# A change to a kernel

A Trainium2 kernel in raw Bass. Each change is traced through the code before it is run; then its result is given, and at the end why.

## The inputs

From the reference program:

~~~python
kernel_name = 'mk_perceiver_d1_seqx_r4_7b1e54'
~~~

The reference program's inputs, by name, type and shape:

~~~text
x: float32 [32, 32, 256]
ctx_1024: float32 [32, 257, 256]
mask_1x1xSxS2_ik1: int32 [1, 1, 32, 257]
L0_xattn_Wq: float32 [256, 256]
L0_xattn_bq: float32 [256]
L0_xattn_Wk: float32 [256, 256]
L0_xattn_bk: float32 [256]
L0_xattn_Wv: float32 [256, 256]
L0_xattn_bv: float32 [256]
L0_xattn_Wo: float32 [256, 256]
L0_xattn_bo: float32 [256]
L0_attn_W_Q: float32 [256, 256]
L0_attn_W_K: float32 [256, 256]
L0_attn_W_V: float32 [256, 256]
L0_attn_W_O: float32 [256, 256]
L0_ffn_router_w: float32 [256, 8]
L0_ffn_w0_kernel: float32 [8, 256, 1368]
L0_ffn_w1_kernel: float32 [8, 256, 1368]
L0_ffn_wo_kernel: float32 [8, 1368, 256]
~~~

## The kernel

This version passes the check below. Parts that the changes do not touch are left out, as marked.

~~~python
from contextlib import ExitStack
import concourse.bass as bass
from concourse import mybir
F32 = mybir.dt.float32
F32R = mybir.dt.float32r
I32 = mybir.dt.int32
ALU = mybir.AluOpType
ACT = mybir.ActivationFunctionType
X = mybir.AxisListType.X
P = 128
B, S, D = 32, 32, 256
SC = 257
NH, DH = 16, 16
KH = D // P
BT = P // S
TT = B // BT
HG = P // S
G = NH // HG
E, CAP = 8, 32
# ... lines 20 to 22 left out
WF = 3
SP_ = SL // P
EPS = 1e-5
# ... lines 26 to 28 left out
MASKED = -1e20
HP = 2
NC_ = 128 + 128 + 16 + 8 + 8 + 128 + HP + 8 + 256
EARLY = 5
PICK, PLACE = 8, 5
def constants():
    import numpy as np
    p = np.arange(P)
    ident = np.eye(P)
    before = (p[:, None] < p[None, :])
# ... lines 39 to 44 left out
    slot = np.broadcast_to(np.arange(E * CAP) - E * CAP, (P, E * CAP))
    parts = [ident, before, np.repeat(cos, 2, 1), sin, -sin, np.tile(causal, (1, BT)), block, expert, slot]
    table = np.concatenate([np.asarray(t, np.float32) for t in parts], 1)
# ... lines 48 to 52 left out
def program(nc, stack, x, ctx_in, mask, weights, xbq, xbk, xbv, xbo, router, w0, w1, wo, table, out):
    def sb(name, shape, dt=F32, scope=stack):
        return scope.enter_context(nc.sbuf_tensor(name, shape, dt))
    def f(ap):
        return ap.bitcast(F32)
    tab = sb("tab", [P, NC_])
# ... lines 59 to 62 left out
    ident, before = column(P), column(P)
# ... lines 64 to 66 left out
    half = sb("half", [P, TT])
    zero = sb("zero", [P, E])
    WT_hi = sb("WT_hi", [P, 8, KH, D], F32R)
    WT_lo = sb("WT_lo", [P, 8, KH, D], F32R)
    x_sb = sb("x_sb", [P, TT, D])
    last_prob = sb("last_prob", [P, TT, NH, 2])
# ... lines 73 to 86 stand in the diff
    early = ExitStack()
    mask_i = sb("mask_i", [P, SC], I32, early)
    mask_add = sb("mask_add", [P, SC], scope=early)
    QT = sb("QT", [P, KH, TT * P], scope=early)
# ... lines 91 to 107 stand in the diff
    ctxT_lo = sb("ctxT_lo", [P, 2, KH, 2 * P], F32R, early)
    KT = sb("KT", [P, 2, KH, SC + 1], scope=early)
    Qb = sb("Qb", [P, 2, KH, HP, S], scope=early)
    Sc = sb("Sc", [P, 2, G, SC + 1], scope=early)
    Pr = sb("Pr", [P, 2, G, SC + 1], scope=early)
# ... lines 113 to 118 left out
    ln_bn = {w: sb("ln_bn" + w, [P, 6], scope=early) for w in "bc"}
    ln_mv = {w: sb("ln_mv" + w, [P, 2], scope=early) for w in "bc"}
# ... lines 121 to 127 stand in the diff
    qTb = sb("qTb", [P, KH, BT, HP, S], scope=early)
    sc2 = sb("sc2", [P, G, BT, S], scope=early)
    pr2 = sb("pr2", [P, G, BT, S], scope=early)
# ... lines 131 to 135 left out
    both_ = sb("both", [P, 2, EARLY, E], scope=early)
# ... lines 137 to 142 left out
    Vm = sb("Vm", [P, 2, NH // HP, 6 * DH], scope=early)
    PTd = sb("PTd", [P, G, HG, BT, S], scope=early)
# ... lines 145 to 153 left out
    Y = sb("Y", [P, TT, 2, D])
    fin = sb("fin", [P, 4, D])
# ... lines 156 to 162 stand in the diff
        p_ready p_inv p_normed v_zero pt_made pt0_ready pt1_ready o_made
        a_last a_lT_made a_lT a_sum a_oT_hi a_oT_lo a_wo_made a_x1
# ... lines 165 to 171 left out
    sm = {n: stack.enter_context(nc.semaphore(n)) for n in names}
    x_in = [stack.enter_context(nc.semaphore(f"x_in{i}")) for i in range(TT // 2)]
    w_in = [stack.enter_context(nc.semaphore(f"w_in{i}")) for i in range(8)]
    stats_moved = [stack.enter_context(nc.semaphore(f"stats_moved{i}")) for i in range(2)]
    ctx_in_sem = [stack.enter_context(nc.semaphore(f"ctx_in{i}")) for i in range(4)]
# ... lines 177 to 179 left out
        return min(P, HF - t * P)
    def product3(pe, dst, a_hi, a_lo, b_hi, b_lo, first, last):
# ... lines 182 to 195 stand in the diff
        for c, (t0, t1) in enumerate(CH):
            if t == t0:
                eng.wait_ge(raw_in[c], 16 * RAW_DMAS[c] * (e + 1))
    def exists(n, count):
        return not isinstance(n, int) or 0 <= n < count
# ... lines 201 to 206 left out
    def halves(ap):
        return ap.rearrange("p (k n) -> p k n", k=KH)
# ... lines 209 to 218 left out
    def inputs_of(t):
        return (bk[0], bk[1]) if t % 2 else (bk[5], bk[2])
    crossed_T = bk[7][:, D:2 * D]
    def spare(t):
        at_ = SC + 1 if not isinstance(t, int) or t < TT - 2 else 2 * P if t == TT - 2 else 3 * P
        return bank[:, 0:G, at_:at_ + P]
# ... lines 225 to 230 stand in the diff
        def run(eng):
            for j in range(3):
                step(j)
            with eng.Fori(3, TT - 1) as j:
# ... lines 235 to 237 left out
    def wait_freed(eng, name, half_, n, ring):
        eng.wait_ge(sm[name], max(NT * half_ + n - ring + 1, 0) + 1)
    ALL = E * HT
    def place(m):
        return divmod(m, NT)
# ... lines 243 to 264 stand in the diff
                dst = bias_raw[KH * i:KH * i + KH, :].rearrange("c (r x) -> c r x", r=HG)
# ... lines 266 to 278 stand in the diff
            sp.wait_ge(sm["p_normed"], b + 1)
            t = b // BT if isinstance(b, int) else (b - r) // BT
# ... lines 281 to 302 stand in the diff
            for c, (t0, t1) in enumerate(CH):
                if not first:
                    for s in ("split_act", "split_dve", "split_pool"):
                        sp.wait_ge(sm[s], HT * (e - 1) + t1 + 1)
                a, z = t0 * P, min(t1 * P, HF)
                for n, w in enumerate((w0, w1)):
                    src = w[bass.ds(e, 1), :, a:z] if not first else w[e:e + 1, :, a:z]
                    sp.dma_start(raw01[:, n, :, a:z], src.rearrange("a (k p) n -> p (a k) n", p=P)).then_inc(raw_in[c], 16)
                full = z // P * P
                src = wo[bass.ds(e, 1), a:full, :] if not first else wo[e:e + 1, a:full, :]
                sp.dma_start(raw2[:, t0:full // P, :], src.rearrange("a (t p) n -> p (a t) n", p=P)).then_inc(raw_in[c], 16)
                if full < z:
                    src = wo[bass.ds(e, 1), full:z, :] if not first else wo[e:e + 1, full:z, :]
                    sp.dma_start(raw2[0:z - full, HT - 1, :], src.rearrange("a p n -> p (a n)")).then_inc(raw_in[c], 16)
        sp.wait_ge(sm["o_made"], B)
        for moved in stats_moved:
            sp.wait_ge(moved, 16 * HG * B // 2)
# ... lines 320 to 323 left out
        for j in range(TT):
            sp.wait_ge(sm["fin_done"], j + 1)
            sp.dma_start(out_v[:, j, :], fin[:, j % 4, :]).then_inc(sm["out_done"], 16)
        sp.wait_ge(sm["out_done"], 16 * TT)
# ... lines 328 to 335 stand in the diff
                last = pe.transpose(dst[:, 0:3 * KH], bias_raw[:, :], ident[0:3 * KH, 0:3 * KH])
            elif kind == "w":
                pe.wait_ge(w_in[i], weight_in(i))
                for k in range(KH):
                    for o in range(KH):
# ... lines 341 to 359 stand in the diff
                    last = pe.transpose(dst[:, k * B:(k + 1) * B], last_raw[:, k * P:(k + 1) * P], ident[0:B, 0:B])
            elif kind == "kl":
                pe.wait_ge(sm["first_act"], n)
                pe.wait_ge(sm["first_dve"], sum(by_dve[:n]))
                for t in range(KH):
                    for k in range(KH):
                        last = product3(pe, dst[:, t * B:(t + 1) * B], WT_hi[:, 1, k, t * P:(t + 1) * P],
# ... lines 367 to 378 stand in the diff
            pe.wait_ge(ctx_in_sem[r], landed)
            if beyond(b, 4):
                pe.wait_ge(sm["pt1_ready"], b - 3)
            elif b > 0:
# ... lines 383 to 388 left out
            last.then_inc(sm["ctx_turned"], 1)
# ... lines 390 to 402 left out
        def values(b, r):
            if not exists(b, B):
                return
            pe.wait_ge(sm["k_ready"], b + 1)
            for t in range(2):
                for k in range(KH):
                    last = product3(pe, bk[5][:, t * D:(t + 1) * D], ctxT_hi[:, r % 2, k, t * P:(t + 1) * P],
                                    ctxT_lo[:, r % 2, k, t * P:(t + 1) * P], WT_hi[:, 2, k, :], WT_lo[:, 2, k, :],
                                    k == 0, k == KH - 1)
            last.then_inc(sm["v_made"], 1)
# ... lines 413 to 428 left out
        def turn_probs(b, r, t):
# ... lines 430 to 436 left out
            else:
                turned = min(b + 4, B) if isinstance(b, int) else b + 4
# ... lines 439 to 443 left out
            for g in range(G):
                dst = spare(0)[:, g, :] if t == 0 else bk[4][:, g * P:(g + 1) * P]
                last = pe.transpose(dst, Pr[:, r % 2, g, t * P:(t + 1) * P], ident)
            last.then_inc(sm["pt_made"], 1)
        def outputs(b, r, t):
# ... lines 449 to 455 left out
            if isinstance(b, int) and b == 0:
                pe.wait_ge(sm["w_lo"], 4)
# ... lines 458 to 471 left out
        def turn_weight(i):
            pe.wait_ge(w_in[i], weight_in(i))
            if i >= WF + 2:
                pe.wait_ge(sm["w_lo"], i - WF - 1)
            for k in range(KH):
                for o in range(KH):
                    last = pe.transpose(bk[(6, 7)[(i - WF) % 2]][:, k * D + o * P:k * D + (o + 1) * P],
                                        w_raw[:, i, o, k * P:(k + 1) * P], ident)
            last.then_inc(sm["w_made"], 1)
        def turn_last(t):
            if not exists(t, TT):
# ... lines 483 to 489 stand in the diff
                pe.wait_ge(sm["b_kT"], t)
                pe.wait_ge(sm["b_qT"], t)
            for k in range(KH):
                last = pe.transpose(last_at(t)[:, k * P:(k + 1) * P], Ot[:, k * P:(k + 1) * P], ident)
# ... lines 494 to 595 left out
        def turn_router(t):
# ... lines 597 to 599 left out
            for k in range(KH):
                last = pe.transpose(back(t)[:, k * P:(k + 1) * P], y2[:, k * P:(k + 1) * P], ident)
            last.then_inc(sm["c_yT_made"], 1)
        def logits(t):
            if not exists(t, TT):
                return
            pe.wait_ge(sm["c_yT"], t + 1)
# ... lines 607 to 620 stand in the diff
                elif u == 1:
                    scores(j - 2)
                elif u == 3:
# ... lines 624 to 629 stand in the diff
                outputs(b - 2, (u - 2) % 4, j - 3 if u < 3 else -1)
                if u > 0:
# ... lines 632 to 643 left out
                    turn_router(j - 3)
                elif u == 1:
# ... lines 646 to 654 stand in the diff
            n = (t1 - t0) * E
# ... lines 656 to 768 left out
        for t in range(TT):
            for k in range(2):
                last = pe.matmul(bk[t][:, 0:D], CT[:, t, k, :], Y[:, t, k, :], start=k == 0, stop=k == 1)
# ... lines 772 to 796 stand in the diff
            ac.activation(WT_hi[:, i, :, :], halves(bk[(6, 7)[(i - WF) % 2]]), ACT.Copy).then_inc(sm["w_hi"], 1)
        def split_ctx(b, r):
            if not exists(b, B):
                return
            ac.wait_ge(sm["ctx_turned"], b + 1)
            if beyond(b, 2):
                ac.wait_ge(sm["v_made"], b - 1)
            ac.activation(ctxT_hi[:, r % 2, :, :], halves(bk[4]), ACT.Copy).then_inc(sm["ctx_hi"], 1)
        def keep_keys(b, r):
# ... lines 806 to 810 left out
            for t in range(KH):
                last = ac.activation(KT[:, r % 2, t, 0:2 * P], bk[5][:, t * D:(t + 1) * D], ACT.Identity,
                                     bias=bk_col[:, t:t + 1])
            last.then_inc(sm["k_ready"], 1)
        def keep_values(b, r):
            if not exists(b, B):
                return
            ac.wait_ge(sm["v_made"], b + 1)
            if beyond(b, 4):
                ac.wait_ge(sm["o_made"], b - 3)
            else:
                ac.wait_ge(sm["v_zero"], 1)
            dst = V[:, r].rearrange("p t m x -> p (t m) x").rearrange("p m (a d) -> p m a d", d=DH)[:, :, 0::2, :]
            ac.activation(dst, bk[5].rearrange("p (m a d) -> p m a d", a=HP, d=DH), ACT.Copy).then_inc(sm["v_ready"], 1)
        def exps(b, r, gs):
            if not exists(b, B):
                return
            for g in gs:
                ac.wait_ge(sm["s_read"], 4 * b + g + 1)
                if g == 0 and beyond(b, 2):
                    ac.wait_ge(sm["pt_made"], 2 * b - 2)
                    ac.wait_ge(stats_moved[r % 2], 8 * HG * (b - r % 2))
# ... lines 833 to 868 left out
        def keep_self_values(t):
            if exists(t, TT):
                ac.wait_ge(sm["diag_zero"], 1)
# ... lines 872 to 898 left out
        def spread_probs(t):
            if not exists(t, TT):
                return
            ac.wait_ge(sm["diag_zero"], 1)
# ... lines 903 to 905 left out
            for b in range(2):
# ... lines 907 to 919 stand in the diff
                    split_norm(j - 1)
                exps(b, u, (0,))
                if u == 2:
# ... lines 923 to 928 stand in the diff
                    spread_probs(j - 2)
# ... lines 930 to 935 left out
                if u == 1:
                    self_exp(j - 2)
# ... lines 938 to 948 stand in the diff
                return
# ... lines 950 to 956 left out
        def keep_expert(half_, q):
            ac.wait_ge(sm["y_made"], done(half_, HT * q + HT - 1))
            for g in range(2):
                dst = Y[q * CAP:(q + 1) * CAP, g::4, one(half_), :].rearrange("p h a n -> p (h a) n")
# ... lines 961 to 1011 left out
        for m in range(ALL):
# ... lines 1013 to 1016 left out
            ac.activation(act[0:w, m % RH, :], bk[m % RH][0:w, 0:SL], ACT.Gelu_apprx_tanh).then_inc(sm["gelu_done"], 1)
# ... lines 1018 to 1020 left out
            ac.activation(hid_hi[0:w, m % RW, :], hid[0:w, m % RH, :], ACT.Copy).then_inc(sm["hhi_done"], 1)
# ... lines 1022 to 1024 left out
    @block_.vector
    def _(ve):
# ... lines 1027 to 1069 stand in the diff
              .then_inc(sm["w_lo"], 1)
        def split_ctx(b, r):
# ... lines 1072 to 1078 left out
        def maxima(b, r, pair, t):
# ... lines 1080 to 1084 left out
            for q in range(2):
# ... lines 1086 to 1089 left out
                ve.tensor_tensor_reduce(Sc[:, r % 2, g, 0:SC], bk[g][:, 0:SC], mask_add[:, :], -0.25, 3e38,
                                        ALU.add, ALU.min, nmax[:, r % 2, g:g + 1]).then_inc(sm["s_read"], 1)
        def invert_sums(b, r):
# ... lines 1093 to 1098 left out
            ve.reciprocal(rinv[:, r % 2, :], Pr[:, r % 2, :, SC]).then_inc(sm["p_inv"], 1)
        def keep_probs(b, r):
# ... lines 1101 to 1105 left out
            ve.tensor_copy(PT[:, r % 2, 1, :, :], bk[4].rearrange("p (g n) -> p g n", g=G)).then_inc(sm["pt1_ready"], 1)
# ... lines 1107 to 1121 left out
        def add_and_norm(t, who, part):
            if not exists(t, TT):
                return
            made, src, dst = ("a_wo_made", front(t), y1) if who == "b" else ("b_wo_made", back(t), y2)
# ... lines 1126 to 1156 left out
        def rotate(t):
# ... lines 1158 to 1163 left out
            turned = qk[:, :].rearrange("p (h d) -> p h d", d=DH)
# ... lines 1165 to 1237 left out
        def choose_early(c):
# ... lines 1239 to 1244 left out
            src = (share, rest)[c]
# ... lines 1246 to 1273 left out
        def choose(t):
            ve.wait_ge(sm["r_neg"], t - EARLY + 1)
            first, last = lowest[:, 0, one(t)], lowest[:, 1, one(t)]
# ... lines 1277 to 1287 left out
            ve.tensor_scalar(tile_of(chosen[:, 1], t), expert_no, last, None, ALU.is_equal).then_inc(sm["r_chosen"], 1)
# ... lines 1289 to 1291 left out
        def slots_of(t):
# ... lines 1293 to 1303 left out
            both = lambda a: a[:, :, one(t)].rearrange("p c a -> p (c a)")
# ... lines 1305 to 1308 left out
        def weigh(t):
            follow_ = (lambda n, ins: follow(t, n, ins)) if t >= EARLY else (lambda n, ins: step_on(ins))
            if t > 0:
                ve.wait_ge(sm["r_weighed"], t)
            ve.tensor_scalar(second[:, :], slot_no, slot_of[:, 1, one(t)], gate[:, 1, one(t)], ALU.is_equal, ALU.mult)
# ... lines 1314 to 1321 stand in the diff
                b = 4 * j + u
                invert_sums(b - 1, (u - 1) % 4)
# ... lines 1324 to 1331 left out
                elif u == 2:
                    split_cross(j - 1)
                    add_probs(j - 2)
                elif u == 3:
# ... lines 1336 to 1341 stand in the diff
                if u == 1:
                    shift_scores(j - 2)
                elif u == 2:
# ... lines 1345 to 1348 left out
                elif u == 3:
                    rotate(j - 1)
# ... lines 1351 to 1356 stand in the diff
        pipeline(step)(ve)
        def disperse(t):
# ... lines 1359 to 1361 left out
            ve.tensor_scalar(disp[:, t % 2, :], C_all[:, t, :], 0.0, None, ALU.not_equal).then_inc(sm["r_disp"], 1)
        def normalise_last():
            ve.wait_ge(sm["p_inv"], B)
            r = (B - 1) % 2
            ve.tensor_tensor(Pr[:, r, :, 0:SC], Pr[:, r, :, 0:SC], rinv[:, r, :].unsqueeze(2).broadcast_to([P, G, SC]),
                             ALU.mult).then_inc(sm["p_normed"], 1)
        def add_rotated(t):
            ve.wait_ge(sm["b_sin"], t + 1)
            ve.tensor_tensor(qk[:, :], qk[:, :], qk_s[:, :, :].rearrange("p h d -> p (h d)"), ALU.add).then_inc(sm["b_rope"], 1)
# ... lines 1371 to 1445 left out
        def keep_expert(half_, q):
            ve.wait_ge(sm["y_made"], done(half_, HT * q + HT - 1))
            for g in range(2, 4):
                dst = Y[q * CAP:(q + 1) * CAP, g::4, one(half_), :].rearrange("p h a n -> p (h a) n")
# ... lines 1450 to 1473 left out
        for j in range(TT):
            ve.wait_ge(sm["comb_made"], j + 1)
            if j >= 4:
                ve.wait_ge(sm["out_done"], 16 * 4)
# ... lines 1478 to 1493 stand in the diff
            if beyond(b, 2):
                po.wait_ge(sm["s_made"], b - 1)
            for_b = slice(b * S, (b + 1) * S) if isinstance(b, int) else bass.ds(b * S, S)
            po.tensor_tensor(Qb[:, r % 2, :, :, :], QT[:, :, for_b].unsqueeze(2).broadcast_to([P, KH, HP, S]),
                             block.unsqueeze(1).unsqueeze(3).broadcast_to([P, KH, HP, S]), ALU.mult)\
              .then_inc(sm["qb_ready"], 1)
            po.tensor_copy(KT[:, r % 2, :, 2 * P:SC], KLT[:, :, one(b)]).then_inc(sm["kl_ready"], 1)
        def by_head(ap):
            return ap.rearrange("p (h d) -> p h d", d=DH)
        def finish_cross(t):
# ... lines 1504 to 1507 left out
            if isinstance(t, int) and t == 0:
                po.wait_ge(sm["vl_in"], 16 * TT)
            for moved in stats_moved:
                po.wait_ge(moved, 8 * HG * (BT * t + BT))
            prob = last_prob[:, one(t), :, 0].rearrange("p a h -> p (a h)")
            po.tensor_tensor(by_head(Ot[:, :]), by_head(tile_of(VL_all, t)), prob.unsqueeze(2).broadcast_to([P, NH, DH]),
                             ALU.mult).then_inc(sm["a_last"], 1)
        def normalise(b, r):
# ... lines 1516 to 1518 left out
            po.tensor_tensor(Pr[:, r % 2, :, 0:SC], Pr[:, r % 2, :, 0:SC], rinv[:, r % 2, :].unsqueeze(2).broadcast_to([P, G, SC]),
                             ALU.mult).then_inc(sm["p_normed"], 1)
        def rotate(t):
# ... lines 1522 to 1525 left out
            po.tensor_tensor(qk[:, :], qk[:, :], qk_s[:, :, :].rearrange("p h d -> p (h d)"), ALU.add).then_inc(sm["b_rope"], 1)
        def scale_probs(t):
# ... lines 1528 to 1531 left out
            po.tensor_tensor(probs, probs, inv2[:, :].unsqueeze(2).broadcast_to([P, NH, S]), ALU.mult).then_inc(sm["b_pn"], 1)
        def power(t, who):
# ... lines 1534 to 1536 left out
            po.tensor_tensor(ln_r[who][:, :], ln_mv[who][:, 1:2], half[:, 0:1], ALU.pow).then_inc(sm[who + "_r"], 1)
        def keep_normed(t):
# ... lines 1539 to 1541 left out
            po.sem_inc(sm["turns_po"], 1)
            po.tensor_copy(tile_of(y_hi, t), y2[:, :]).then_inc(sm["c_rounded"], 1)
# ... lines 1544 to 1556 stand in the diff
                elif u == 2:
                    scale_probs(j - 2)
                    power(j - 1, "b")
                elif u == 3:
# ... lines 1561 to 1605 left out
~~~

## The check

Each version is built for the chip and then run in the instruction-level simulator with its race detector on. The run must end, and the outputs must be finite and agree with the reference within bounds. A version can fail by a data race, a semaphore race, a deadlock, NaN or inf, wrong values, a read of memory that it has not written, or a refusal by the build. The simulator fills memory that was never written with NaN and refuses most reads of bytes that still belong to an earlier tile.

## Change 1, to the kernel above

~~~diff
--- before.py
+++ after.py
@@ -73,14 +73,33 @@
     crossed = ExitStack()
     VL_all = sb("VL_all", [P, TT, D], scope=crossed)
     crossed.close()
-    y_hi, y_lo = sb("y_hi", [P, TT, D], F32R), sb("y_lo", [P, TT, D], F32R)
+    y_hi = sb("y_hi", [P, TT, D], F32R)
+    turned = ExitStack()
+    xnT_hi = [sb("xnT_hi0", [P, KH, TT // 2 * P], F32R, turned)]
+    xnT_lo = [sb("xnT_lo0", [P, KH, TT // 2 * P], F32R, turned)]
+    turned.close()
+    y_lo = sb("y_lo", [P, TT, D], F32R)
     bias_col = sb("bias_col", [P, 3 * KH])
     bq_col, bk_col, bv_col = (bias_col[:, KH * i:KH * i + KH] for i in range(3))
     bo_row = sb("bo_row", [P, D])
     router_sb = sb("router_sb", [P, KH, E])
+    opening = ExitStack()
+    xn = [sb("xn0", [P, TT // 2, D], scope=opening)]
+    bias_raw = sb("bias_raw", [3 * KH, P], scope=opening)
+    bn = sb("bn", [P, TT, 6], scope=opening)
+    mv = sb("mv", [P, TT, 2], scope=opening)
+    rstd = sb("rstd", [P, TT], scope=opening)
+    last_raw = sb("last_raw", [B, D], scope=opening)
+    lastT_hi = sb("lastT_hi", [P, KH, B], F32R, opening)
+    lastT_lo = sb("lastT_lo", [P, KH, B], F32R, opening)
+    vl = sb("vl", [B, D], scope=opening)
+    opening.close()
     C_all = sb("C_all", [P, TT, E * CAP])
     attended = ExitStack()
     V = sb("V", [P, 4, 2, NH // HP, 3 * DH], scope=attended)
+    xn += [sb("xn1", [P, TT // 2, D], scope=attended)]
+    xnT_hi += [sb("xnT_hi1", [P, KH, TT // 2 * P], F32R, attended)]
+    xnT_lo += [sb("xnT_lo1", [P, KH, TT // 2 * P], F32R, attended)]
     attended.close()
     XT_hi = sb("XT_hi", [P, KH, E, SL], F32R)
     XT_lo = sb("XT_lo", [P, KH, E, SL], F32R)
@@ -91,17 +110,7 @@
     KLT = sb("KLT", [P, KH, B], scope=early)
     ctx_raw = sb("ctx_raw", [P, 4, KH, D], scope=early)
     prep = ExitStack()
-    bias_raw = sb("bias_raw", [3 * KH, P], scope=prep)
-    xn = sb("xn", [P, TT, D], scope=prep)
-    bn = sb("bn", [P, TT, 6], scope=prep)
-    mv = sb("mv", [P, TT, 2], scope=prep)
-    rstd = sb("rstd", [P, TT], scope=prep)
-    xnT_hi = sb("xnT_hi", [P, KH, TT * P], F32R, prep)
-    xnT_lo = sb("xnT_lo", [P, KH, TT * P], F32R, prep)
-    last_raw = sb("last_raw", [B, D], scope=prep)
-    lastT_hi = sb("lastT_hi", [P, KH, B], F32R, prep)
-    lastT_lo = sb("lastT_lo", [P, KH, B], F32R, prep)
-    sb("before_w_raw", [P, 2 * KH * B * (S - 1)], scope=prep)
+    sb("before_w_raw", [P, 10696], scope=prep)
     w_raw = sb("w_raw", [P, 8, KH, D], scope=prep)
     prep.close()
     ctxT_hi = sb("ctxT_hi", [P, 2, KH, 2 * P], F32R, early)
@@ -121,7 +130,6 @@
     ln_r = {w: sb("ln_r" + w, [P, 1], scope=early) for w in "bc"}
     y1, y2 = sb("y1", [P, D], scope=early), sb("y2", [P, D], scope=early)
     yT_hi, yT_lo = sb("yT_hi", [P, KH, P], F32R, early), sb("yT_lo", [P, KH, P], F32R, early)
-    vl = C_all[0:B, 0, :]
     qk_s = sb("qk_s", [P, 2 * NH, DH], scope=early)
     qk = sb("qk", [P, 2 * D], scope=early)
     kT = sb("kT", [P, KH, P], scope=early)
@@ -156,7 +164,7 @@
     bank = stack.enter_context(nc.psum_tensor("bank", [P, 8, 512], F32))
     bk = [bank[:, i, :] for i in range(8)]
     vl_rows = nc.dram_tensor("vl_rows", (B, D), F32, kind="Internal").ap()
-    names = """const_in vl_out vl_in bias_in bo_in last_in w_made w_hi w_lo router_in mask_in xbo_done
+    names = """const_in table_in lx_made lx_hi lx_lo lq_made lq_kept vl_out vl_in bias_in bo_in last_in w_made w_hi w_lo router_in mask_in xbo_done
         ones_set maskb_set ln1_stats ln1_var ln1_rstd ln1_done
         first_made first_act first_dve
         ctx_turned ctx_hi ctx_lo k_made v_made k_ready kl_ready v_ready qb_ready s_made s_read
@@ -182,14 +190,17 @@
         pe.matmul(dst, a_hi, b_lo, start=first, stop=False)
         pe.matmul(dst, a_lo, b_hi, start=False, stop=False)
         return pe.matmul(dst, a_hi, b_hi, start=False, stop=last)
-    slots = [("bias", 0)] + [("w", i) for i in range(WF)] + [("lastT", 0), ("kl", 0), ("vl", 0)]
-    slots += [("xT", c) for c in range(4)] + [("q", c) for c in range(4)]
+    slots = [("w", 0), ("w", 1), ("bias", 0), ("lastT", 0), ("xT", 0), ("xT", 1), ("w", 2), ("q", 0), ("q", 1), ("kl", 0), ("vl", 0)]
     by_dve = [k in ("w", "xT", "lastT") for k, _ in slots]
+    ROOM = (0, 1, 2, 3, 6, 7)
+    def slot_bank(n):
+        return bk[ROOM[n % len(ROOM)]]
+    def slot(kind, i):
+        return slots.index((kind, i))
     def free_slot(eng, n):
-        if n >= 8:
-            eng.wait_ge(sm["first_act"], n - 7)
-            if any(by_dve[:n - 7]):
-                eng.wait_ge(sm["first_dve"], sum(by_dve[:n - 7]))
+        if n >= len(ROOM):
+            eng.wait_ge(sm["first_act"], n - len(ROOM) + 1)
+            eng.wait_ge(sm["first_dve"], sum(by_dve[:n - len(ROOM) + 1]))
     NS = len(slots)
     RAW_DMAS = [3, 3, 4]
     def split_ready(eng, e, t):
@@ -225,6 +236,8 @@
     def values_of(t):
         return Vm[:, int(isinstance(t, int) and t == TT - 1)]
     BY_HEAD = (0, 1, 4, 5)
+    def late_tokens(j, u, part):
+        return {(0, 3, 0): (0,), (0, 3, 1): (1,), (1, 0, 0): (2,), (1, 0, 1): (3,)}.get((j, u, part), ()) if isinstance(j, int) else ()
     def late_weights(j, u):
         return {0: (3, 4), 1: (5, 6), 2: (7,)}.get(u, ()) if isinstance(j, int) and j == 0 else ()
     def pipeline(step):
@@ -243,22 +256,21 @@
     def done(half_, n):
         return NT * half_ + n + 2
     block_ = stack.enter_context(nc.Block())
+    def load_weight(eng, i):
+        if i in BY_HEAD:
+            src = weights[i].rearrange("(r c x) n -> c r x n", r=HG, c=KH)
+            for c in range(KH):
+                eng.dma_start(w_raw[:, i, c, :], src[c]).then_inc(w_in[i], 16)
+        else:
+            eng.dma_start(w_raw[:, i, :, :], weights[i].rearrange("(o p) n -> p o n", p=P)).then_inc(w_in[i], 16)
     @block_.sync
     def _(sp):
-        def load_weight(i):
-            if i in BY_HEAD:
-                src = weights[i].rearrange("(r c x) n -> c r x n", r=HG, c=KH)
-                for c in range(KH):
-                    sp.dma_start(w_raw[:, i, c, :], src[c]).then_inc(w_in[i], 16)
-            else:
-                sp.dma_start(w_raw[:, i, :, :], weights[i].rearrange("(o p) n -> p o n", p=P)).then_inc(w_in[i], 16)
-        sp.dma_start(tab[:, :], table).then_inc(sm["const_in"], 16)
+        sp.dma_start(tab[:, 0:P], table[:, 0:P]).then_inc(sm["const_in"], 16)
         x_v = x.rearrange("(j b) s d -> (b s) j d", b=BT)
-        for i in range(TT // 2):
+        def load_x(i):
             sp.dma_start(x_sb[:, 2 * i:2 * i + 2, :], x_v[:, 2 * i:2 * i + 2, :]).then_inc(x_in[i], 16)
-        for i in range(WF):
-            load_weight(i)
-        sp.dma_start(last_raw[:, :], ctx_in[:, SC - 1, :]).then_inc(sm["last_in"], 16)
+        load_x(0)
+        load_x(1)
         for i, vec in enumerate((xbq, xbk, xbv)):
             if i < 2:
                 src = vec.rearrange("(r c x) -> c r x", r=HG, c=KH)
@@ -266,13 +278,15 @@
             else:
                 src, dst = vec.rearrange("(k p) -> k p", p=P), bias_raw[KH * i:KH * i + KH, :]
             sp.dma_start(dst, src).then_inc(sm["bias_in"], 16)
-        def load_ctx(j, first):
+        def first_ctx(b):
+            src = ctx_in[b:b + 1, 0:2 * P, :].rearrange("a (t p) d -> p (a t) d", p=P)
+            sp.dma_start(ctx_raw[:, b, :, :], src).then_inc(ctx_in_sem[b], 16)
+        def load_ctx(j):
             for u in range(4):
                 b = 4 * j + u
                 if beyond(b, 6):
                     move_stats(b - 6, (u - 6) % 4)
-                if not first:
-                    sp.wait_ge(sm["ctx_turned"], b - 3)
+                sp.wait_ge(sm["ctx_turned"], b - 3)
                 src = ctx_in[bass.ds(b, 1), 0:2 * P, :] if not isinstance(b, int) else ctx_in[b:b + 1, 0:2 * P, :]
                 sp.dma_start(ctx_raw[:, u, :, :], src.rearrange("a (t p) d -> p (a t) d", p=P)).then_inc(ctx_in_sem[u], 16)
         def move_stats(b, r):
@@ -281,22 +295,29 @@
             rows = last_prob[r * S:(r + 1) * S, one(t)].rearrange("p a h k -> p (a h) k").rearrange("p (g h) k -> p g h k", h=HG)
             for h in range(HG):
                 sp.dma_start(rows[:, :, h, :], Pr[h * S:(h + 1) * S, r % 2, :, SC - 1:SC + 1]).then_inc(stats_moved[r % 2], 16)
-        load_ctx(0, True)
-        sp.dma_start(bo_row[:, :], xbo.rearrange("(a n) -> a n", a=1).broadcast_to([P, D])).then_inc(sm["bo_in"], 16)
+        first_ctx(0)
+        sp.dma_start(last_raw[:, :], ctx_in[:, SC - 1, :]).then_inc(sm["last_in"], 16)
+        sp.dma_start(tab[:, P:NC_], table[:, P:NC_]).then_inc(sm["table_in"], 16)
+        first_ctx(1)
         for h in range(HG):
             sp.dma_start(mask_i[h * S:(h + 1) * S, :], mask[0, 0]).then_inc(sm["mask_in"], 16)
+        load_x(2)
+        load_x(3)
+        first_ctx(2)
+        first_ctx(3)
+        sp.dma_start(bo_row[:, :], xbo.rearrange("(a n) -> a n", a=1).broadcast_to([P, D])).then_inc(sm["bo_in"], 16)
         for i in range(WF, 8):
-            load_weight(i)
+            load_weight(sp, i)
         sp.dma_start(router_sb[:, :, :], router.rearrange("(k p) e -> p k e", p=P)).then_inc(sm["router_in"], 16)
-        sp.wait_ge(sm["first_act"], 1 + [k for k, _ in slots].index("vl"))
-        sp.dma_start(vl_rows, vl).then_inc(sm["vl_out"], 16)
+        sp.wait_ge(sm["first_act"], slot("vl", 0) + 1)
+        sp.dma_start(vl_rows, vl[:, :]).then_inc(sm["vl_out"], 16)
         sp.wait_ge(sm["vl_out"], 16)
         for j in range(TT):
             src = vl_rows[BT * j:BT * j + BT, :].unsqueeze(1).broadcast_to([BT, S, D])
             sp.dma_start(VL_all[:, j, :], src).then_inc(sm["vl_in"], 16)
-        load_ctx(1, False)
+        load_ctx(1)
         with sp.Fori(2, TT) as j:
-            load_ctx(j, False)
+            load_ctx(j)
         for b in range(B - 6, B):
             move_stats(b, b % 4)
         def load_expert(e, first):
@@ -328,8 +349,9 @@
     @block_.tensor
     def _(pe):
         pe.wait_ge(sm["const_in"], 16)
-        for n, (kind, i) in enumerate(slots):
-            dst = bk[n % 8]
+        def prepare(n):
+            kind, i = slots[n]
+            dst = slot_bank(n)
             free_slot(pe, n)
             if kind == "bias":
                 pe.wait_ge(sm["bias_in"], 48)
@@ -341,19 +363,11 @@
                         last = pe.transpose(dst[:, k * D + o * P:k * D + (o + 1) * P],
                                             w_raw[:, i, o, k * P:(k + 1) * P], ident)
             elif kind == "xT":
-                pe.wait_ge(sm["ln1_done"], 2 * i + 2)
-                for k in range(KH):
-                    for j in range(2):
-                        last = pe.transpose(dst[:, k * D + j * P:k * D + (j + 1) * P],
-                                            xn[:, 2 * i + j, k * P:(k + 1) * P], ident)
+                last = turn_tokens(i, dst)
             elif kind == "q":
-                t, n0 = i // 2, i % 2 * 512
-                if i == 0:
-                    pe.wait_ge(sm["first_act"], n)
-                    pe.wait_ge(sm["first_dve"], sum(by_dve[:n]))
-                for k in range(KH):
-                    last = product3(pe, dst, WT_hi[:, 0, k, t * P:(t + 1) * P], WT_lo[:, 0, k, t * P:(t + 1) * P],
-                                    xnT_hi[:, k, n0:n0 + 512], xnT_lo[:, k, n0:n0 + 512], k == 0, k == KH - 1)
+                pe.wait_ge(sm["first_act"], slot("xT", 1) + 1)
+                pe.wait_ge(sm["first_dve"], sum(by_dve[:slot("xT", 1) + 1]))
+                last = queries(0, i, dst)
             elif kind == "lastT":
                 pe.wait_ge(sm["last_in"], 16)
                 for k in range(KH):
@@ -367,12 +381,34 @@
                                         WT_lo[:, 1, k, t * P:(t + 1) * P], lastT_hi[:, k, :], lastT_lo[:, k, :],
                                         k == 0, k == KH - 1)
             elif kind == "vl":
+                pe.wait_ge(sm["first_act"], n)
+                pe.wait_ge(sm["first_dve"], sum(by_dve[:n]))
                 for k in range(KH):
                     last = product3(pe, dst[0:B, 0:D], lastT_hi[:, k, :], lastT_lo[:, k, :], WT_hi[:, 2, k, :],
                                     WT_lo[:, 2, k, :], k == 0, k == KH - 1)
             last.then_inc(sm["first_made"], 1)
-        pe.wait_ge(sm["first_act"], NS)
-        pe.wait_ge(sm["first_dve"], sum(by_dve))
+        def turn_tokens(i, dst):
+            pe.wait_ge(sm["ln1_done"], 2 * i + 2)
+            for k in range(KH):
+                for j in range(2):
+                    last = pe.transpose(dst[:, k * D + j * P:k * D + (j + 1) * P],
+                                        xn[i // 2][:, 2 * (i % 2) + j, k * P:(k + 1) * P], ident)
+            return last
+        def queries(part, t, dst):
+            for k in range(KH):
+                last = product3(pe, dst, WT_hi[:, 0, k, t * P:(t + 1) * P], WT_lo[:, 0, k, t * P:(t + 1) * P],
+                                xnT_hi[part][:, k, :], xnT_lo[part][:, k, :], k == 0, k == KH - 1)
+            return last
+        def late(n):
+            pe.wait_ge(sm["w_lo"], 8 - WF)
+            if n < 2:
+                pe.wait_ge(sm["lx_lo"], n)
+                turn_tokens(2 + n, bk[6]).then_inc(sm["lx_made"], 1)
+            else:
+                pe.wait_ge(sm["lx_hi"], 2)
+                pe.wait_ge(sm["lx_lo"], 2)
+                pe.wait_ge(sm["lq_kept"], n - 2)
+                queries(1, n - 2, bk[6]).then_inc(sm["lq_made"], 1)
         def turn_ctx(b, r, landed):
             if not exists(b, B):
                 return
@@ -483,7 +519,7 @@
                 return
             pe.wait_ge(sm["a_last"], t + 1)
             if isinstance(t, int) and t == 0:
-                pe.wait_ge(sm["w_lo"], 8 - WF)
+                pe.wait_ge(sm["lq_kept"], 2)
             if isinstance(t, int) and t == TT - 1:
                 pe.wait_ge(sm["v_ready"], B)
             elif beyond(t, 1):
@@ -607,14 +643,24 @@
             for k in range(KH):
                 last = pe.matmul(back(t)[:, 0:E], yTf[:, k, :], router_sb[:, k, :], start=k == 0, stop=k == KH - 1)
             last.then_inc(sm["c_logits_made"], 1)
+        for n in range(2):
+            prepare(n)
         turn_ctx(0, 0, 16)
+        for n in range(2, slot("w", 2) + 1):
+            prepare(n)
         keys(0, 0)
-        values(0, 0)
+        for n in range(slot("q", 0), slot("vl", 0)):
+            prepare(n)
         turn_ctx(1, 1, 16)
+        prepare(slot("vl", 0))
+        pe.wait_ge(sm["first_act"], NS)
+        pe.wait_ge(sm["first_dve"], sum(by_dve))
         def step(j):
             for u in range(4):
                 b = 4 * j + u
                 energies(b, u)
+                if isinstance(j, int) and b == 0:
+                    values(0, 0)
                 if u == 0:
                     project_self(j - 2, True)
                     project_out(j - 3)
@@ -624,6 +670,8 @@
                     turn_self_probs(j - 2)
                     turn_norm(j - 1)
                 turn_ctx(b + 2, (u + 2) % 4, 16 * (j + 1 + (u + 2) // 4))
+                for n in late_tokens(j, u, 0):
+                    late(n)
                 if u == 0:
                     keys(b + 1, (u + 1) % 4)
                     turn_qk(j - 2)
@@ -646,9 +694,11 @@
                     turn_last(j - 1)
                 elif u == 3:
                     self_outputs(j - 2)
-                values(b + 1, (u + 1) % 4)
                 for i in late_weights(j, u):
                     turn_weight(i)
+                for n in late_tokens(j, u, 1):
+                    late(n)
+                values(b + 1, (u + 1) % 4)
         pipeline(step)(pe)
         pe.sem_inc(sm["h_made"], 1)
         def positions(t0, t1):
@@ -772,25 +822,27 @@
             last.then_inc(sm["comb_made"], 1)
     @block_.scalar
     def _(ac):
-        for n, (kind, i) in enumerate(slots):
-            src = bk[n % 8]
+        for i in range(WF):
+            load_weight(ac, i)
+        def prepare(n):
+            kind, i = slots[n]
+            src = slot_bank(n)
             ac.wait_ge(sm["first_made"], n + 1)
             if kind == "bias":
                 last = ac.activation(bias_col[:, :], src[:, 0:3 * KH], ACT.Copy)
             elif kind == "w":
                 last = ac.activation(WT_hi[:, i, :, :], src.rearrange("p (k n) -> p k n", k=KH), ACT.Copy)
             elif kind == "xT":
-                last = ac.activation(xnT_hi[:, :, i * D:(i + 1) * D], src.rearrange("p (k n) -> p k n", k=KH), ACT.Copy)
+                last = ac.activation(xnT_hi[0][:, :, i * D:(i + 1) * D], src.rearrange("p (k n) -> p k n", k=KH), ACT.Copy)
             elif kind == "q":
-                t, n0 = i // 2, i % 2 * 512
-                last = ac.activation(QT[:, t, n0:n0 + 512], src, ACT.Identity, bias=bq_col[:, t:t + 1])
+                last = ac.activation(QT[:, i, 0:512], src, ACT.Identity, bias=bq_col[:, i:i + 1])
             elif kind == "lastT":
                 last = ac.activation(lastT_hi[:, :, :], src[:, 0:KH * B].rearrange("p (k b) -> p k b", k=KH), ACT.Copy)
             elif kind == "kl":
                 for t in range(KH):
                     last = ac.activation(KLT[:, t, :], src[:, t * B:(t + 1) * B], ACT.Identity, bias=bk_col[:, t:t + 1])
             elif kind == "vl":
-                last = ac.activation(vl, src[0:B, 0:D], ACT.Copy)
+                last = ac.activation(vl[:, :], src[0:B, 0:D], ACT.Copy)
             last.then_inc(sm["first_act"], 1)
         def split_weight(i):
             ac.wait_ge(sm["w_made"], i - WF + 1)
@@ -907,13 +959,29 @@
                 last = ac.activation(PTd[b * S:(b + 1) * S, :, :, b, :],
                                      spare(t)[b * S:(b + 1) * S].rearrange("p g (h s) -> p g h s", s=S), ACT.Copy)
             last.then_inc(sm["b_pT_act"], 1)
+        def late(n):
+            if n < 2:
+                ac.wait_ge(sm["lx_made"], n + 1)
+                ac.activation(xnT_hi[1][:, :, n * D:(n + 1) * D], halves(bk[6]), ACT.Copy).then_inc(sm["lx_hi"], 1)
+            else:
+                ac.wait_ge(sm["lq_made"], n - 1)
+                ac.activation(QT[:, n - 2, 512:1024], bk[6], ACT.Identity, bias=bq_col[:, n - 2:n - 1]).then_inc(sm["lq_kept"], 1)
+        for n in range(2):
+            prepare(n)
         split_ctx(0, 0)
+        for n in range(2, slot("w", 2) + 1):
+            prepare(n)
+        ac.wait_ge(sm["first_act"], slot("bias", 0) + 1)
         keep_keys(0, 0)
-        keep_values(0, 0)
+        for n in range(slot("q", 0), slot("vl", 0)):
+            prepare(n)
         split_ctx(1, 1)
+        prepare(slot("vl", 0))
         def step(j):
             for u in range(4):
                 b = 4 * j + u
+                if isinstance(j, int) and b == 0:
+                    keep_values(0, 0)
                 if u == 0:
                     keep_self_values(j - 2)
                 elif u == 3:
@@ -923,6 +991,8 @@
                     split_cross(j - 1)
                 split_ctx(b + 2, u)
                 exps(b, u, (1, 2, 3))
+                for n in late_tokens(j, u, 0):
+                    late(n)
                 if u == 0:
                     keep_self_keys(j - 2)
                 elif u == 3:
@@ -938,11 +1008,13 @@
                     keep_last(j - 1)
                 if u == 3:
                     split_self(j - 2)
+                for i in late_weights(j, u):
+                    split_weight(i)
+                for n in late_tokens(j, u, 1):
+                    late(n)
                 keep_values(b + 1, (u + 1) % 4)
                 if u == 2 and isinstance(j, int) and j == TT - 1:
                     early_exp()
-                for i in late_weights(j, u):
-                    split_weight(i)
         pipeline(step)(ac)
         def split(half_, n):
             if half_ >= E // EQ:
@@ -1027,43 +1099,47 @@
         ve.memset(ones[:, :], 1.0)
         ve.memset(zero[:, :], 0.0)
         ve.memset(half[:, :], -0.5).then_inc(sm["ones_set"], 1)
-        ve.memset(V[:, :, :, :, :], 0.0).then_inc(sm["v_zero"], 1)
-        ve.memset(PTd[:, :, :, :, :], 0.0)
-        ve.memset(Vm[:, :, :, :], 0.0).then_inc(sm["diag_zero"], 1)
-        def low(n, kind, i):
+        def low(n):
+            kind, i = slots[n]
             ve.wait_ge(sm["first_act"], n + 1)
-            src = bk[n % 8]
+            src = slot_bank(n)
             if kind == "w":
                 hi, lo = WT_hi[:, i, :, :], WT_lo[:, i, :, :]
             elif kind == "xT":
-                hi, lo = xnT_hi[:, :, i * D:(i + 1) * D], xnT_lo[:, :, i * D:(i + 1) * D]
+                hi, lo = xnT_hi[0][:, :, i * D:(i + 1) * D], xnT_lo[0][:, :, i * D:(i + 1) * D]
             if kind == "lastT":
                 hi, lo = lastT_hi[:, :, :], lastT_lo[:, :, :]
                 src = src[:, 0:KH * B].rearrange("p (k b) -> p k b", k=KH)
             else:
                 src = halves(src)
             ve.tensor_tensor(lo, src, f(hi), ALU.subtract).then_inc(sm["first_dve"], 1)
-        for j in range(TT):
-            if j % 2 == 0:
-                ve.wait_ge(x_in[j // 2], 16)
-            ve.bn_stats(bn[:, j, :], x_sb[:, j, :]).then_inc(sm["ln1_stats"], 1)
-        ve.wait_ge(sm["ln1_stats"], TT)
-        for j in range(TT):
-            ve.bn_aggr(mv[:, j, :], bn[:, j, :]).then_inc(sm["ln1_stats"], 1)
-        ve.wait_ge(sm["ln1_stats"], 2 * TT)
-        ve.tensor_scalar(mv[:, :, 1], mv[:, :, 1], EPS, None, ALU.add).then_inc(sm["ln1_var"], 1)
-        for n, (kind, i) in enumerate(slots):
-            if kind in ("w", "lastT"):
-                low(n, kind, i)
-        ve.wait_ge(sm["ln1_rstd"], 1)
-        for j in range(TT):
-            ve.tensor_scalar(xn[:, j, :], x_sb[:, j, :], mv[:, j, 0:1], rstd[:, j:j + 1], ALU.subtract, ALU.mult)\
-              .then_inc(sm["ln1_done"], 1)
-        for n, (kind, i) in enumerate(slots):
-            if kind == "xT":
-                low(n, kind, i)
-        ve.wait_ge(sm["mask_in"], 64)
-        ve.tensor_scalar(mask_add[:, :], mask_i[:, :], 0.0, MASKED * 4.0, ALU.is_equal, ALU.mult).then_inc(sm["maskb_set"], 1)
+        def statistics(part):
+            tiles = range(TT // 2 * part, TT // 2 * (part + 1))
+            for j in tiles:
+                if j % 2 == 0:
+                    ve.wait_ge(x_in[j // 2], 16)
+                ve.bn_stats(bn[:, j, :], x_sb[:, j, :]).then_inc(sm["ln1_stats"], 1)
+            ve.wait_ge(sm["ln1_stats"], TT * part + TT // 2)
+            for j in tiles:
+                ve.bn_aggr(mv[:, j, :], bn[:, j, :]).then_inc(sm["ln1_stats"], 1)
+            ve.wait_ge(sm["ln1_stats"], TT * part + TT)
+            both = mv[:, tiles[0]:tiles[-1] + 1, 1]
+            ve.tensor_scalar(both, both, EPS, None, ALU.add).then_inc(sm["ln1_var"], 1)
+        def norm_tokens(part):
+            ve.wait_ge(sm["ln1_rstd"], part + 1)
+            for n in range(TT // 2):
+                j = TT // 2 * part + n
+                ve.tensor_scalar(xn[part][:, n, :], x_sb[:, j, :], mv[:, j, 0:1], rstd[:, j:j + 1], ALU.subtract, ALU.mult)\
+                  .then_inc(sm["ln1_done"], 1)
+        def set_mask():
+            ve.wait_ge(sm["mask_in"], 64)
+            ve.wait_ge(sm["table_in"], 16)
+            ve.tensor_scalar(mask_add[:, :], mask_i[:, :], 0.0, MASKED * 4.0, ALU.is_equal, ALU.mult).then_inc(sm["maskb_set"], 1)
+        def late(n):
+            if n < 2:
+                ve.wait_ge(sm["lx_hi"], n + 1)
+                ve.tensor_tensor(xnT_lo[1][:, :, n * D:(n + 1) * D], halves(bk[6]), f(xnT_hi[1][:, :, n * D:(n + 1) * D]),
+                                 ALU.subtract).then_inc(sm["lx_lo"], 1)
         def split_weight(i):
             ve.wait_ge(sm["w_hi"], i - WF + 1)
             ve.tensor_tensor(WT_lo[:, i, :, :], halves(bk[(6, 7)[(i - WF) % 2]]), f(WT_hi[:, i, :, :]), ALU.subtract)\
@@ -1314,8 +1390,19 @@
             follow_(5, ve.tensor_scalar(tile_of(C_all, t), slot_no, slot_of[:, 0, one(t)], gate[:, 0, one(t)],
                                         ALU.is_equal, ALU.mult))
             ve.tensor_tensor(tile_of(C_all, t), tile_of(C_all, t), second[:, :], ALU.add).then_inc(sm["r_weighed"], 1)
+        statistics(0)
+        low(slot("w", 0))
+        low(slot("w", 1))
+        norm_tokens(0)
         split_ctx(0, 0)
+        low(slot("lastT", 0))
+        low(slot("xT", 0))
+        low(slot("xT", 1))
+        low(slot("w", 2))
+        statistics(1)
+        set_mask()
         split_ctx(1, 1)
+        norm_tokens(1)
         ve.wait_ge(sm["maskb_set"], 1)
         def step(j):
             for u in range(4):
@@ -1336,6 +1423,8 @@
                     split_norm(j - 1)
                     spread_probs(j - 2)
                 split_ctx(b + 2, u)
+                for n in late_tokens(j, u, 0):
+                    late(n)
                 if u == 0:
                     add_and_norm(j - 3, "c", 1)
                     spread_queries(j - 2)
@@ -1351,6 +1440,8 @@
                     split_self(j - 2)
                 for i in late_weights(j, u):
                     split_weight(i)
+                for n in late_tokens(j, u, 1):
+                    late(n)
                 if isinstance(j, int) and j == TT - 1:
                     if u == 2:
                         shift_early()
@@ -1478,16 +1569,22 @@
             ve.tensor_tensor(fin[:, j % 4, :], bk[j][:, 0:D], x_sb[:, j, :], ALU.add).then_inc(sm["fin_done"], 1)
     @block_.gpsimd
     def _(po):
+        po.memset(V[:, :, :, :, :], 0.0).then_inc(sm["v_zero"], 1)
         po.wait_ge(sm["ones_set"], 1)
-        po.wait_ge(sm["ln1_var"], 1)
-        po.tensor_tensor(rstd[:, :], mv[:, :, 1], half[:, :], ALU.pow).then_inc(sm["ln1_rstd"], 1)
-        po.wait_ge(sm["const_in"], 16)
-        po.wait_ge(sm["bo_in"], 16)
-        po.wait_ge(sm["ln1_done"], TT)
-        for j in range(TT):
-            po.tensor_tensor(x_sb[:, j, :], x_sb[:, j, :], bo_row[:, :], ALU.add).then_inc(sm["xbo_done"], 1)
-        po.wait_ge(sm["first_act"], NS)
-        po.wait_ge(sm["first_dve"], sum(by_dve))
+        for part in range(2):
+            tiles = slice(TT // 2 * part, TT // 2 * (part + 1))
+            po.wait_ge(sm["ln1_var"], part + 1)
+            po.tensor_tensor(rstd[:, tiles], mv[:, tiles, 1], half[:, tiles], ALU.pow).then_inc(sm["ln1_rstd"], 1)
+            if part == 0:
+                po.memset(PTd[:, :, :, :, :], 0.0)
+                po.memset(Vm[:, :, :, :], 0.0).then_inc(sm["diag_zero"], 1)
+        po.wait_ge(sm["table_in"], 16)
+        po.wait_ge(sm["first_act"], slot("kl", 0) + 1)
+        def add_bias(u):
+            po.wait_ge(sm["bo_in"], 16)
+            po.wait_ge(sm["ln1_done"], TT)
+            for j in (2 * u, 2 * u + 1):
+                po.tensor_tensor(x_sb[:, j, :], x_sb[:, j, :], bo_row[:, :], ALU.add).then_inc(sm["xbo_done"], 1)
         def spread(b, r):
             if not exists(b, B):
                 return
@@ -1544,13 +1641,17 @@
             po.wait_ge(sm["c_rounded"], t + 1)
             po.tensor_tensor(tile_of(y_lo, t), y2[:, :], f(tile_of(y_hi, t)), ALU.subtract).then_inc(sm["c_kept"], 1)
         spread(0, 0)
-        po.wait_ge(sm["xbo_done"], TT)
         def step(j):
             for u in range(4):
                 spread(4 * j + u + 1, (u + 1) % 4)
                 if u == 1:
                     finish_cross(j - 1)
                 normalise(4 * j + u - 1, (u - 1) % 4)
+                if isinstance(j, int) and j == 0:
+                    add_bias(u)
+                elif isinstance(j, int) and j == 1 and u == 0:
+                    po.wait_ge(sm["xbo_done"], TT)
+                    po.wait_ge(sm["lq_kept"], 2)
                 if u == 0:
                     power(j - 3, "c")
                     keep_normed(j - 3)
~~~

### Trace

1. Hunks in order.
- Layout: `turned` (xnT_hi0/lo0) sits under `y_lo`; `opening` (xn0, bias_raw, bn, mv, rstd, last_raw, lastT, vl) sits under `C_all`; xn1 and xnT_hi1/lo1 join `V` in `attended`; `before_w_raw` becomes 10696 words.
- Semaphores table_in, lx_made, lx_hi, lx_lo, lq_made, lq_kept are added.
- There are 11 slots over banks 0-3, 6, 7; `free_slot` and `late_tokens` change.
- SP: reordered loads and a split table; weights 0-2 load from ACT.
- PE, ACT, DVE: preparation interleaves with contexts 0 and 1; `late` uses bank 6; `values(0, 0)` moves into the loop.
- Pool: takes over the memsets, does rstd in two parts, and runs `add_bias` in trip 0.

2. Space.
- Old prep before w_raw: 512+8192+192+64+32+8192+8192+1024+256+256+15872 = 42784 bytes. New: 10696*4 = 42784, so `w_raw` keeps its address.
- `opening`: 4096+512+192+64+32+1024+256+256+1024 = 7456, under C_all's 8192.
- `turned`: 8192, equal to y_lo.
- `attended`: 12288 for V plus 3*4096 = 24576. XT_hi and XT_lo together take 128*SL bytes. The definition of SL is left out; eight tiles of CAP 32 slots per expert suggest 256, giving 32768, which covers it.

3. Are the overlays ordered?
- `y_lo` is first written by Pool's `keep_normed(0)` at j=3. Pool has waited `first_act >= slot("kl", 0) + 1` = 10, which follows both q products.
- `C_all` is written by `weigh`, downstream of Pool's `vl_in` wait, and so after the store of `vl`.
- xn1 and V are disjoint within one scope.
- Ot and similar tiles that may lie under w_raw come after Pool's `lq_kept` wait. PE's `late` itself waits `w_lo` 8-3 = 5, so dropping that wait from `turn_last` loses nothing.

4. Slot banks: w0→0, w1→1, bias→2, lastT→3, xT0→6, xT1→7, w2→0, q0→1, q1→2, kl→3, vl→6. `free_slot(6)` needs act 1, dve 1; n=7 needs 2, 2; n=8 needs 3, 2; n=9 needs 4, 3; n=10 needs 5, 4. DVE runs low for w0, w1, lastT, xT0, xT1, w2, which is slot order, so the counts name the right readers. Context work uses banks 4 and 5, outside ROOM. Before `energies` takes banks 0-3, PE waits first_act 11 and first_dve 6.

5. Operands in the preparation. q waits act 6 and dve 5, covering WT[0] and xnT0. kl waits act 9 and dve 6; vl waits act 10 and dve 6. `keys(0, 0)` now runs before the global wait: is WT[1] ready? Its own waits are left out. ACT rounds weight 1 in `prepare(1)` before `split_ctx(0, 0)`, and DVE runs `low(slot("w", 1))` before its own. A wait on ctx_hi and ctx_lo would therefore cover them, since the Trainium skill's PSUM page calls the ScalarE and VectorE queues strict FIFO and other code already counts on one increment after several writes. bk_col and bq_col are closed on ACT by `ac.wait_ge(sm["first_act"], slot("bias", 0) + 1)`.

6. Statistics. Part 0: 4 bn_stats, wait 4; 4 bn_aggr, wait 8; ln1_var 1. Part 1: wait 12, then 16; ln1_var 2. Pool's pow waits part+1, and `norm_tokens` waits ln1_rstd part+1. xT i waits ln1_done 2i+2 = 2, 4, 6, 8 with index `xn[i // 2][:, 2 * (i % 2) + j]`: tiles 0-1, 2-3, then xn1 the same.

7. Can the prologue hang? SP issues tab, x0, x1, biases, contexts, table, mask, x2, x3 and weights without a wait. DVE's low(w0) and low(w1) need only PE and ACT slots 0 and 1; `norm_tokens(0)` needs Pool's first pow, after a V memset and ones_set. PE's xT0 then gets ln1_done 2. DVE `split_ctx(0, 0)` needs ACT's, which sits before slot 2. `statistics(1)` needs x_in[2] and [3]. Pool then waits table_in and act 10, which depend on nothing later from Pool. No cycle.

8. The table. PE's ident is columns 0:128, under const_in. Pool reads `block` after table_in. DVE waits table_in in `set_mask`. Later users follow these.

9. `late` on bank 6. w_lo 5 means weights 3, 5 and 7 have left bank 6. At (0,3), n=0: lx_made 1; ACT lx_hi 1; DVE waits lx_hi 1 and gives lx_lo 1. n=1: PE waits lx_lo 1; lx_lo reaches 2. At (1,0), n=2: waits lx_hi 2 and lx_lo 2; lq_made 1; lq_kept 1. n=3: waits lq_kept 1; lq_kept 2. No two engines meet in the bank. `outputs(0)` runs at j=0, u=2, and its bank is left out; `pe.wait_ge(sm["w_lo"], 4)` there fits bank 7. `turn_last(0)` at (1,2) waits lq_kept 2.

10. Does DVE's `late(0)` block ACT's `exps(3, (1, 2, 3))`, which precedes ACT's late? It would if a `maxima` pair came after it. The printed DVE body after `split_ctx(b + 2, u)` holds only branches on u, late weights and late tokens up to the tail; the gap there begins inside the u==2 branch. Hence `maxima` likely lies earlier and s_read can reach 16. PE, ACT and DVE keep one order: context, part 0, the rest, weights, part 1, values.

11. `values(0, 0)` follows `energies(0)`; ACT's `keep_values(0, 0)` comes before exps and waits v_made 1 and v_zero 1. PE's values needs k_ready 1, already given. `split_ctx(2)` waits v_made 1, available since `values(0, 0)` precedes `turn_ctx(2)` on PE.

12. Pool in the loop. At j=0, `add_bias(u)` covers tiles 2u and 2u+1, after ln1_done 8, so no norm still reads x_sb. At (1,0), spread(5) and normalise(3) precede the wait for xbo_done 8 and lq_kept 2; `energies(4)` needs only spread(4), and turning the probabilities of batch 3 needs normalise(3), both issued. The second half of QT is first read at b=16, well after. The late QT writes to columns 512:1024 run beside reads of columns below 512, which are disjoint bytes.

13. Stats: `exps(4)` needs stats_moved[0] = 8*4*4 = 128, the moves for batches 0 and 2; SP issues them while loading contexts 6 and 8, behind ctx_turned waits already satisfied.

14. No fault is found on the printed lines. The riskiest new access is the reuse of bank 6 for late tokens beside the loop, closed by `pe.wait_ge(sm["w_lo"], 8 - WF)` and the lx_lo/lq_kept waits. What remains uncertain is the left-out waits of `keys`, the value of SL and the total of semaphores. The forecast is a pass.

Verdict before the run: it passes the check (chance of passing: 79 in 100).

### Result

The version passed the check. It also gave the right result on a Trainium2 chip.

## Why change 1 passed

A near version failed with a data race:

~~~text
RaceCondition: Single-core race (core 0)
READ(bias_col) without proper synchronization with prior op WRITE(bias_col) which is Activation instruction #9, but this READ is only synchronized with Activation instructions through #8.
Prior Instruction I-5380 : ACT Activation wait:S[first_made]>=3 out=[dt.float32@bias_col_set:[[6, 128], [1, 6]]] in=[dt.float32@bank_set+1024:[[4096, 128], [1, 6]], 0, 1, 0] func=ActivationFunctionType.Copy  update:S[first_act]++1
[cut]
~~~

From that version to this one:

~~~diff
--- before.py
+++ after.py
@@ -972,4 +972,5 @@
         for n in range(2, slot("w", 2) + 1):
             prepare(n)
+        ac.wait_ge(sm["first_act"], slot("bias", 0) + 1)
         keep_keys(0, 0)
         for n in range(slot("q", 0), slot("vl", 0)):
~~~

The easiest break was context 0's keys running before the whole preparation is awaited. The old PE waited `first_act` for `NS` before `turn_ctx(0, 0, 16)`, so `k_made` carried completion of the bias copy. Now `keys(0, 0)` comes earlier, and `keep_keys(0, 0)` reads `bk_col`, part of `bias_col`, which the same ACT queue wrote in slot 2. `ac.wait_ge(sm["first_act"], slot("bias", 0) + 1)`, a wait for 3, keeps that right.

The near version lacks exactly this line. Its message names the write as ACT I-5380, waiting `first_made` >= 3, which fits slot 2, and says the read is synchronized only through Activation instruction #8, the write being #9. ACT issues five weight loads (two, two, one), then w0, w1, `split_ctx(0, 0)`, bias. Counted so, #8 is likely that context split, learned through `keys`. The reader is not named; likely the Identity activation in `keep_keys(0, 0)`.

The rule comes from the message, and the Trainium skill's Vector engine page agrees: queue order does not make a same-engine read after write on ScalarE safe, with a stale ScalarE accumulator output used as `scale` measured. The q activations have PE's wait for `first_act` 6 behind them.

The trace in hindsight. The forecast was right. Step 5 decided it by naming `ac.wait_ge(sm["first_act"], slot("bias", 0) + 1)` as what closes `bk_col`, though step 14 ranked bank 6 as the riskiest place instead. One detail is false: step 9 puts `turn_last(0)` at (1,2), but the printed lines put `turn_last(j - 1)` directly under `elif u == 1:`, so it runs at (1,1); the last late product is issued at (1,0), so the conclusion stands. The recounted figures hold: 42784, 7456, 8192 and 24576 bytes, the slot waits, 16 and 128.

Step 5's order for `WT[1]` rested on left-out waits in `keys`; the passing run settles it in the simulator and the chip result agrees, while the message's #8 fits an order learned from the context split. Step 2's SL of 256, step 9's bank for `outputs(0)` and step 12's needs of `energies(4)` were guesses; the pass settles that the build fits and that no race or hang follows.

To carry over. When preparation is interleaved with the first work items and a global wait moves later, check each ScalarE bias operand written earlier on the same queue for a completion wait that still reaches its first reader; queue order does not supply it.
